# A change to a kernel

A Trainium2 kernel in Tile for eight cores. Each change is traced through the code before it is run; then its result is given, and at the end why.

## The inputs

From the reference program:

~~~python
kernel_name = 'mk_conv_preact_d2_conv_nchw384_34d6cf'
~~~

The reference program's inputs, by name, type and shape, before any split over the cores:

~~~text
x: bfloat16 [8, 384, 64, 64]
L0_conv_Wq: bfloat16 [384, 384]
L0_conv_bq: bfloat16 [384]
L0_conv_Wk: bfloat16 [384, 384]
L0_conv_bk: bfloat16 [384]
L0_conv_Wv: bfloat16 [384, 384]
L0_conv_bv: bfloat16 [384]
L0_conv_Wfc: bfloat16 [384, 384]
L0_conv_bfc: bfloat16 [384]
L1_conv_fft_filter: bfloat16 [384, 8, 5]
L1_conv_w_in: bfloat16 [384, 384]
L1_conv_w_dw: bfloat16 [384, 1, 3, 3]
L1_conv_w_out: bfloat16 [384, 192]
~~~

## The kernel

This version passes the check below.

~~~python
import numpy as np
import ml_dtypes
import concourse.bass as bass
import concourse.tile as tile
from concourse import mybir
from concourse.libnrt import (
    PhysicalAddress,
    get_dma_mask_from_physical,
    logical_to_physical_core_id,
)
DT = mybir.dt
BF = DT.bfloat16
F32 = DT.float32
AF = mybir.ActivationFunctionType
OP = mybir.AluOpType
ENG = mybir.EngineType
NP_BF = ml_dtypes.bfloat16
C = 384
NPR = 8
LANDINGS = ((0, 1, 2, 3, 4), (5, 6, 7))
PIECES = (slice(0, 2), slice(2, 3))
N_ENGINES = 8
def input_shard_spec():
    return {"x": (("core_a", "core_b", "hbm"), None, None, None)}
def _tables():
    inv = 1.0 / 10000.0 ** (np.arange(0, 192, 2, dtype=np.float64) / 192.0)
    freq = np.repeat(inv, 2)
    sign = np.concatenate([-np.ones(96), np.ones(96)])
    p = np.arange(128)
    cos = np.zeros((128, 12, 192))
    sin = np.zeros((128, 12, 192))
    for pr in range(8):
        a = (8 * pr + p // 16)[:, None] * freq[None]
        cos[:, pr], sin[:, pr] = np.cos(a), np.sin(a) * sign
    for pc in range(4):
        a = (16 * pc + p % 16)[:, None] * freq[None]
        cos[:, 8 + pc], sin[:, 8 + pc] = np.cos(a), np.sin(a) * sign
    return cos.astype(NP_BF), sin.astype(NP_BF)
def _dft():
    y, x = np.meshgrid(np.arange(8), np.arange(8), indexing="ij")
    phi = np.zeros((64, 64))
    sel = np.zeros((64, 40))
    k = 0
    for u in range(8):
        for v in range(8):
            u2, v2 = (-u) % 8, (-v) % 8
            if (u2, v2) < (u, v):
                continue
            arg = 2 * np.pi * (u * y + v * x) / 8
            waves = [np.cos(arg)] if (u2, v2) == (u, v) else [np.cos(arg), np.sin(arg)]
            for wv in waves:
                phi[k] = (wv / np.linalg.norm(wv)).ravel()
                if v <= 4 and v2 <= 4:
                    sel[k, u * 5 + v] += 0.5
                    sel[k, u2 * 5 + v2] += 0.5
                elif v <= 4:
                    sel[k, u * 5 + v] = 1.0
                else:
                    sel[k, u2 * 5 + v2] = 1.0
                k += 1
    assert k == 64
    phi2 = np.zeros((128, 128))
    for pt in range(2):
        pix = (y * 16 + pt * 8 + x).ravel()
        phi2[pt * 64 : pt * 64 + 64, pix] = phi
    sel2 = np.concatenate([sel, sel], 0)
    return phi2, sel2
def kernel(tc, ins, outs):
    nc = tc.nc
    out = outs[0]
    cos_np, sin_np = _tables()
    phi2, sel2 = _dft()
    grp = np.arange(C) // 12
    gm = (grp[:, None] == grp[None, :]).astype(NP_BF)
    const = lambda a, n: nc.inline_tensor(np.ascontiguousarray(a), name=n)
    d_cos = const(cos_np, "c_cos")
    d_sin = const(sin_np, "c_sin")
    d_mats = const(np.concatenate([phi2.T, phi2, np.eye(128), np.tile(np.eye(64), (2, 1)),
                                   np.kron(np.eye(2), np.ones((64, 64)))], 1).astype(NP_BF), "c_mats")
    d_sel = const(sel2.T.astype(NP_BF), "c_sel")
    d_gm = const(gm.reshape(3, 128, C).transpose(1, 0, 2), "c_gm")
    ov = out.rearrange("b (t p) (c h) w -> c p b t (h w)", p=128, c=8)
    from contextlib import ExitStack
    with ExitStack() as es:
        P = lambda name, bufs, **kw: es.enter_context(tc.tile_pool(name=name, bufs=bufs, **kw))
        PSUM = bass.MemoryType.PSUM
        pers = P("pers", 1)
        psum = P("psum", 5, space=PSUM)
        nc.scalar.preload_act_table_set("natural_log_exp_and_others")
        xr = [pers.tile([128, 3, 512], BF, name=f"x_{i}") for i in range(NPR)]
        mats = pers.tile([128, 4 * 128 + 64], BF, name="mats")
        FWD, INV, IDN = (mats[:, i * 128 : (i + 1) * 128] for i in range(3))
        ID64 = mats[:, 384:448]
        HB = mats[:, 448:576]
        gmt = pers.tile([128, 3, C], BF, name="gmt")
        wT = {n: pers.tile([128, 3, C], BF, name=f"wT_{n}") for n in ("in", "out")}
        warmw = pers.tile([128, 128], BF, name="warmw")
        warmx = pers.tile([128, 512], BF, name="warmx")
        H = pers.tile([128, C], F32, name="H")
        D = pers.tile([128, 27, 64], BF, name="D")
        t2 = [pers.tile([128, 66, 66], BF, name=f"t2_{t}") for t in range(3)]
        sm = lambda n, w, d=F32: pers.tile([128, w] if isinstance(w, int) else [128, *w], d, name=n)
        def bank(dtype=F32):
            return psum.tile([128, 512 if dtype == F32 else 1024], dtype, name="bank", tag="bank")
        def warm(n, rhs=None):
            ps = bank()
            for _ in range(n):
                nc.tensor.matmul(ps[:], warmw[:], (warmx if rhs is None else rhs)[:, 0:512], start=True, stop=True)
        def group_affine(st, tag, n, eps=1e-5):
            parts = sm(f"parts_{tag}", (3, 3, 2), BF)
            rest = sm(f"rest_{tag}", (3, 2))
            nc.vector.tensor_copy(parts[:, :, 0], st[:])
            nc.vector.tensor_tensor(out=rest[:], in0=st[:], in1=parts[:, :, 0], op=OP.subtract)
            nc.vector.tensor_copy(parts[:, :, 1], rest[:])
            nc.vector.tensor_tensor(out=parts[:, :, 2], in0=rest[:], in1=parts[:, :, 1], op=OP.subtract)
            g = psum.tile([128, 3, 6], F32, name="bank", tag="bank")
            for mt in range(3):
                kts = [kt for kt in range(3) if abs(kt - mt) < 2]
                for kt in kts:
                    nc.tensor.matmul(g[:, mt, :], gmt[:, kt, mt * 128 : mt * 128 + 128],
                                     parts[:, kt].rearrange("p s v -> p (s v)"), start=(kt == kts[0]), stop=(kt == kts[-1]))
            warm(5)
            gs = sm(f"gs_{tag}", (3, 2))
            nc.vector.tensor_reduce(out=gs[:], in_=g[:].rearrange("p m (s v) -> p m v s", v=2), op=OP.add,
                                    axis=mybir.AxisListType.X)
            nc.vector.tensor_scalar(out=gs[:], in0=gs[:], scalar1=1.0 / (12 * n), scalar2=None, op0=OP.mult)
            var, rs, nb = sm(f"var_{tag}", 3), sm(f"rs_{tag}", 3), sm(f"nb_{tag}", 3)
            nc.vector.tensor_tensor(out=var[:], in0=gs[:, :, 0], in1=gs[:, :, 0], op=OP.mult)
            nc.vector.tensor_tensor(out=var[:], in0=gs[:, :, 1], in1=var[:], op=OP.subtract)
            nc.vector.tensor_scalar(out=var[:], in0=var[:], scalar1=0.0, scalar2=eps, op0=OP.max, op1=OP.add)
            nc.scalar.activation(out=var[:], in_=var[:], func=AF.Ln)
            nc.scalar.activation(out=rs[:], in_=var[:], func=AF.Exp, scale=-0.5)
            nc.vector.scalar_tensor_tensor(out=nb[:], in0=gs[:, :, 0], scalar=-1.0, in1=rs[:], op0=OP.mult, op1=OP.mult)
            return rs, nb
        def to_pairs(ap):
            return ap.rearrange("p a (y x) -> p y a x", x=16)
        def rows(ap):
            return ap.rearrange("p (y a x) -> p y a x", a=4, x=16)
        es.enter_context(tc.manual_schedule(engines={ENG.PE, ENG.Activation, ENG.DVE, ENG.Pool, ENG.SP}))
        with tc.tile_pool(name="ph1", bufs=1) as ph1, tc.tile_pool(name="tmp1", bufs=2) as tmp, \
             tc.tile_pool(name="psG", bufs=1, space=PSUM) as psG:
            ld = nc.sync.dma_start
            ldT = nc.sync.dma_start_transpose
            wsrc = {"k": "L0_conv_Wk", "v": "L0_conv_Wv", "q": "L0_conv_Wq", "fc": "L0_conv_Wfc"}
            for n in wsrc:
                wT[n] = ph1.tile([128, 3, C], BF, name=f"wT_{n}")
            xv = ins["x"].rearrange("b (t p) (c h) w -> b c p t (h w)", p=128, c=8)
            row = lambda n: ins[n].rearrange("(a c) -> a c", a=1)
            cos = ph1.tile([128, 12, 192], BF, name="cos")
            sin = ph1.tile([128, 12, 192], BF, name="sin")
            bpad = ph1.tile([128, 3, C], BF, name="bpad")
            nc.gpsimd.memset(warmw[:], 0.0)
            nc.gpsimd.memset(warmx[:], 0.0)
            nc.gpsimd.memset(bpad[:], 0.0)
            wo = ph1.tile([128, 3, 192], BF, name="wo")
            fil = ph1.tile([128, 3, 40], BF, name="fil")
            wdw = ph1.tile([128, 3, 9], BF, name="wdw")
            sel = ph1.tile([40, 128], BF, name="sel")
            bfc_b = ph1.tile([128, 3], BF, name="bfc_b")
            for i in range(NPR):
                ld(out=xr[i][:], in_=xv[0, i])
            ld(out=gmt[:], in_=d_gm[:])
            ldT(out=wT["k"][:], in_=ins[wsrc["k"]][:, :])
            ld(out=bpad[0:1, 0], in_=row("L0_conv_bk"))
            ld(out=bpad[0:1, 1], in_=row("L0_conv_bv"))
            ld(out=cos[:], in_=d_cos[:])
            ld(out=sin[:], in_=d_sin[:])
            ld(out=bpad[0:1, 2], in_=row("L0_conv_bq"))
            ldT(out=wT["q"][:], in_=ins[wsrc["q"]][:, :])
            ld(out=mats[:], in_=d_mats[:])
            def late_loads():
                ld(out=bfc_b[:], in_=ins["L0_conv_bfc"].rearrange("(t p) -> p t", p=128))
                fil_v = ins["L1_conv_fft_filter"].rearrange("(q t c) u v -> q c t (u v)", q=2, t=3)
                wdw_v = ins["L1_conv_w_dw"].rearrange("(q t c) o u v -> q c t (o u v)", q=2, t=3)
                for q in range(2):
                    ld(out=fil[64 * q : 64 * q + 64], in_=fil_v[q])
                    ld(out=wdw[64 * q : 64 * q + 64], in_=wdw_v[q])
                ld(out=sel[:], in_=d_sel[:])
                ld(out=wo[:], in_=ins["L1_conv_w_out"].rearrange("(o p) c -> p o c", p=128))
                ldT(out=wT["v"][:], in_=ins[wsrc["v"]][:, :])
                ldT(out=wT["fc"][:], in_=ins[wsrc["fc"]][:, :])
                ldT(out=wT["in"][:], in_=ins["L1_conv_w_in"][:, :])
            ones = ph1.tile([128, 128], BF, name="ones")
            nc.gpsimd.memset(ones[:], 0.0)
            nc.gpsimd.memset(ones[0:1, :], 1.0)
            eps6 = ph1.tile([128, 1], F32, name="eps6")
            nc.gpsimd.memset(eps6[:], 1e-6)
            xnt = [ph1.tile([128, 12, 144], BF, name=f"xnt_{i}") for i in range(3)]
            for x_ in xnt:
                nc.gpsimd.memset(x_[:, :, 128:129], 1.0)
            GS = [ph1.tile([128, 4, 128], BF, name=f"GS_{j}") for j in range(3)]
            for g_ in GS:
                nc.gpsimd.memset(g_[:, 3, :], 0.0)
            kvT = ph1.tile([128, 3, 128], BF, name="kvT")
            nc.gpsimd.memset(kvT[:], 0.0)
            act_copy = lambda o, i: nc.scalar.copy(out=o, in_=i)
            bst = ph1.tile([128, 2, NPR, 6], F32, name="bst")
            as1 = ph1.tile([128, 2, NPR], F32, name="as1")
            for i in range(NPR):
                for t in range(2):
                    nc.vector.bn_stats(out=bst[:, t, i], in_=xr[i][:, t])
                junk = tmp.tile([128, 512], BF, name="junk")
                nc.scalar.activation(out=junk[:], in_=xr[i][:, 2], func=AF.Copy, accum_out=as1[:, 0, i : i + 1])
                junk = tmp.tile([128, 512], BF, name="junk")
                nc.scalar.activation(out=junk[:], in_=xr[i][:, 2], func=AF.Square, accum_out=as1[:, 1, i : i + 1])
                if i >= 3:
                    warm(2, xr[i][:, 0])
            st1 = sm("st1", (3, 2))
            mv = sm("mv", (2, 2))
            for t in range(2):
                nc.vector.bn_aggr(out=mv[:, t], in_=bst[:, t].rearrange("p a b -> p (a b)"))
            nc.vector.tensor_copy(st1[:, 0:2, 0], mv[:, :, 0])
            nc.vector.tensor_tensor(out=st1[:, 0:2, 1], in0=mv[:, :, 0], in1=mv[:, :, 0], op=OP.mult)
            nc.vector.tensor_tensor(out=st1[:, 0:2, 1], in0=st1[:, 0:2, 1], in1=mv[:, :, 1], op=OP.add)
            nc.vector.tensor_reduce(out=st1[:, 2, :], in_=as1[:], op=OP.add, axis=mybir.AxisListType.X)
            nc.vector.tensor_scalar(out=st1[:, 2, :], in0=st1[:, 2, :], scalar1=1.0 / 4096, scalar2=None, op0=OP.mult)
            rs1, nb1 = group_affine(st1, "1", 1)
            xn = [ph1.tile([128, 1536], BF, name=f"xn_{i}") for i in range(NPR)]
            xnv = [x_[:].rearrange("p (t a k) -> p t a k", t=3, a=4) for x_ in xn]
            phv = [x_[:].rearrange("p (a j k) -> p j a k", j=3, a=4) for x_ in xn]
            def normalise(i):
                for t in range(3):
                    nc.vector.tensor_scalar(out=to_pairs(xnv[i][:, t]), in0=rows(xr[i][:, t]),
                                            scalar1=rs1[:, t : t + 1], scalar2=nb1[:, t : t + 1],
                                            op0=OP.mult, op1=OP.add)
            normalise(0)
            G = psG.tile([128, 3, 512], F32, name="G", tag="G")
            jobs = [(n[0], int(n[1])) for n in "k0 k1 q0 k2 k3 q1 k4 k5 q2 k6 q3 k7 q4 q5 q6 q7".split()]
            st = [dict() for _ in jobs]
            def project(s):
                n, i = jobs[s]
                raw = st[s]["raw"] = tmp.tile([128, 4, C], BF, name="raw", bufs=4)
                for a in range(4):
                    ps = bank()
                    for ct in range(3):
                        nc.tensor.matmul(ps[:, 0:C], xnv[i][:, ct, a, :], wT[n][:, ct], start=(ct == 0), stop=False)
                    nc.tensor.matmul(ps[:, 0:C], ones[:], bpad[:, 0 if n == "k" else 2], start=False, stop=True)
                    nc.scalar.activation(out=raw[:, a], in_=ps[:, 0:C], func=AF.Copy, scale=0.125 if n == "q" else 1.0)
            def rope_mult(s):
                n, i = jobs[s]
                raw = st[s]["raw"]
                p1 = st[s]["p1"] = tmp.tile([128, 4, C], BF, name="p1", bufs=4)
                p2 = st[s]["p2"] = tmp.tile([128, 4, C], BF, name="p2", bufs=2)
                tabs = lambda tb: (tb[:, i].unsqueeze(1).to_broadcast([128, 4, 192]), tb[:, 8:12])
                sp = lambda ap: ap.rearrange("p a (s c) -> p a s c", s=2)
                for z in range(2):
                    zs = slice(192 * z, 192 * z + 192)
                    nc.vector.tensor_tensor(out=p1[:, :, zs], in0=raw[:, :, zs], in1=tabs(cos)[z], op=OP.mult)
                    nc.gpsimd.tensor_tensor(out=sp(p2[:, :, zs]), in0=sp(raw[:, :, zs])[:, :, ::-1, :],
                                            in1=sp(tabs(sin)[z]), op=OP.mult)
            def rope_add(s):
                p1, p2 = st[s]["p1"], st[s]["p2"]
                nc.vector.tensor_tensor(out=p1[:], in0=p1[:], in1=p2[:], op=OP.add)
            def exp(s):
                e = st[s]["e"] = tmp.tile([128, 4, C], BF, name="e", bufs=2)
                nc.scalar.activation(out=e[:], in_=st[s]["p1"][:], func=AF.Exp)
            def elu(s):
                n, i = jobs[s]
                p1, e = st[s]["p1"], st[s]["e"]
                ph = st[s]["ph"] = tmp.tile([128, 4, C], BF, name="ph", bufs=2)
                nc.vector.tensor_scalar(out=p1[:], in0=p1[:], scalar1=1.0, scalar2=None, op0=OP.add)
                nc.vector.tensor_scalar(out=e[:], in0=e[:], scalar1=1.0, scalar2=None, op0=OP.min)
                nc.vector.tensor_tensor(out=ph[:], in0=p1[:], in1=e[:], op=OP.max)
                if n == "q":
                    ldT(out=xn[i][:].rearrange("p (b k) -> p b k", k=128), in_=ph[:].rearrange("p a c -> p (a c)"))
            def consume(s):
                n, i = jobs[s]
                if n == "q":
                    return
                ph = st[s]["ph"]
                xt = xnt[i % 3][:].rearrange("p (t a) k -> p a t k", t=3)
                for a in range(4):
                    for j in range(3):
                        nc.tensor.matmul(G[:, j, 0:387], ph[:, a, 128 * j : 128 * j + 128], xt[:, a, :, 0:129],
                                         start=(i == 0 and a == 0), stop=(i == NPR - 1 and a == 3))
            def token_major(s):
                n, i = jobs[s]
                if n == "k":
                    ldT(out=xnt[i % 3][:, :, 0:128], in_=xn[i][:])
            bfc = sm("bfc", 3)
            wod = ph1.tile([128, 3, 3, 2, 64], BF, name="wod")
            def late_weights():
                nc.gpsimd.tensor_copy(bfc[:], bfc_b[:])
                for d in range(2):
                    nc.gpsimd.tensor_copy(wod[:, :, :, d, :], wo[:].rearrange("p o (t c) -> p o t c", t=3))
                for o in range(3):
                    ldT(out=wT["out"][:, :, o * 128 : o * 128 + 128], in_=wod[:, o].rearrange("p t d c -> p (t d c)"))
                nc.gpsimd.tensor_tensor(
                    out=D[:], in0=ID64.unsqueeze(1).to_broadcast([128, 27, 64]),
                    in1=wdw[:].rearrange("p t k -> p (t k)").unsqueeze(2).to_broadcast([128, 27, 64]), op=OP.mult)
                pt = bank(BF)
                for t in range(3):
                    nc.tensor.transpose(pt[0:40, t * 128 : t * 128 + 128], fil[:, t], IDN)
                filT = ph1.tile([40, C], BF, name="filT")
                act_copy(filT[:], pt[0:40, 0:C])
                ps = bank()
                nc.tensor.matmul(ps[:, 0:C], sel[:], filT[:], start=True, stop=True)
                act_copy(H[:], ps[:, 0:C])
            def borders():
                for t in range(3):
                    nc.gpsimd.memset(t2[t][:, 0, :], 0.0)
                    nc.gpsimd.memset(t2[t][:, 65, :], 0.0)
                    nc.gpsimd.memset(t2[t][:, 1:65, 0:1], 0.0)
                    nc.gpsimd.memset(t2[t][:, 1:65, 65:66], 0.0)
            ksum = sm("ksum", 3)
            KSB = ph1.tile([128, 3, 128], BF, name="KSB")
            GT = [ph1.tile([128, 4, 128], BF, name=f"GT_{j}") for j in range(3)]
            MT = [ph1.tile([128, C], BF, name=f"MT_{j}") for j in range(3)]
            def kv_evacuate():
                for j in range(3):
                    src = G[:, j, 0:387].rearrange("p (t k) -> p t k", t=3)[:, :, 0:128]
                    if j == 1:
                        act_copy(GS[j][:, 0:3], src)
                    else:
                        nc.vector.tensor_copy(GS[j][:, 0:3], src)
                    nc.vector.tensor_copy(GS[j][:, 3, 0:1], G[:, j, 128:129])
                nc.vector.tensor_copy(ksum[:], G[:, :, 128])
                for j in range(3):
                    nc.vector.tensor_scalar(out=KSB[:, j], in0=HB, scalar1=ksum[:, j : j + 1], scalar2=None, op0=OP.mult)
            def kv_transpose():
                for j in range(3):
                    pt = bank(BF)
                    for t in range(4):
                        nc.tensor.transpose(pt[:, 128 * t : 128 * t + 128], GS[j][:, t], IDN)
                    act_copy(GT[j][:], pt[:, 0:512].rearrange("p (t d) -> p t d", t=4))
            def kv_project():
                ps = bank()
                for j in range(3):
                    for t in range(4):
                        w = wT["v"][:, t] if t < 3 else bpad[:, 1]
                        nc.tensor.matmul(ps[:, 128 * j : 128 * j + 128], w[:, 128 * j : 128 * j + 128], GT[j][:, t],
                                         start=(t == 0), stop=(t == 3))
                for h in range(2):
                    hs = slice(64 * h, 64 * h + 64)
                    nc.vector.tensor_copy(kvT[hs, :, hs], ps[hs, 0:C].rearrange("p (j d) -> p j d", j=3)[:, :, hs])
            def kv_out():
                for j in range(3):
                    ps = bank()
                    nc.tensor.matmul(ps[:, 0:C], kvT[:, j], wT["fc"][:, j], start=True, stop=True)
                    act_copy(MT[j][:], ps[:, 0:C])
            s12 = sm("s12", (3, 2, NPR))
            s1, s2 = s12[:, :, 0], s12[:, :, 1]
            us = [None] * NPR
            rr = [None] * NPR
            def norm(i):
                z = psG.tile([128, 3, 512], F32, name="G", tag="G")
                for j in range(3):
                    nc.tensor.matmul(z[:, j], KSB[:, j], phv[i][:, j], start=True, stop=True)
                ln = tmp.tile([128, 3, 512], F32, name="ln", bufs=1)
                nc.scalar.activation(out=ln[:], in_=z[:], func=AF.Ln, bias=eps6[:])
                rr[i] = tmp.tile([128, 3, 512], BF, name="r", bufs=3)
                nc.scalar.activation(out=rr[i][:], in_=ln[:], func=AF.Exp, scale=-1.0)
            def scale(i):
                us[i] = tmp.tile([128, 3, 512], BF, name="u", bufs=3)
                eng = nc.vector if i < 2 else nc.gpsimd
                eng.tensor_tensor(out=us[i][:].rearrange("p j (a k) -> p j a k", a=4), in0=phv[i],
                                        in1=rr[i][:].rearrange("p j (a k) -> p j a k", a=4), op=OP.mult)
            def fc(i):
                for o in range(3):
                    ps = bank()
                    for j in range(3):
                        nc.tensor.matmul(ps[:], MT[j][:, o * 128 : o * 128 + 128],
                                         us[i][:, j].rearrange("p (a y x) -> p y a x", a=4, x=16),
                                         start=(j == 0), stop=(j == 2))
                    nc.vector.scalar_tensor_tensor(out=xr[i][:, o], in0=ps[:], scalar=bfc[:, o : o + 1], in1=xr[i][:, o],
                                                   op0=OP.add, op1=OP.add, accum_out=s1[:, o, i : i + 1])
            def square(i):
                for o in range(3):
                    junk = tmp.tile([128, 512], BF, name="junk")
                    if o < (2 if i == NPR - 1 else 1):
                        nc.scalar.activation(out=junk[:], in_=xr[i][:, o], func=AF.Square, accum_out=s2[:, o, i : i + 1])
                    else:
                        nc.vector.scalar_tensor_tensor(out=junk[:], in0=xr[i][:, o], scalar=1.0, in1=xr[i][:, o],
                                                       op0=OP.mult, op1=OP.mult, accum_out=s2[:, o, i : i + 1])
            ns = len(jobs)
            at = lambda f, s: f(s) if 0 <= s < ns else None
            at8 = lambda f, s: f(s) if 0 <= s < NPR else None
            KV = jobs.index(("k", NPR - 1)) + 4
            for s in range(KV + NPR + 3):
                t = s - KV - 1
                if s < ns and jobs[s][0] == "k" and jobs[s][1] + 1 < NPR:
                    normalise(jobs[s][1] + 1)
                at(token_major, s - 2)
                if t == 0:
                    kv_transpose()
                at8(norm, t)
                if t == 0:
                    kv_project()
                at(rope_add, s - 2)
                at(exp, s - 2)
                at(rope_mult, s - 1)
                at(consume, s - 4)
                if s == KV:
                    kv_evacuate()
                if t == 0:
                    kv_out()
                at(project, s)
                at8(scale, t)
                i = t - 1 if t < 3 else t - 2 if t > 3 else -1
                at8(fc, i)
                at8(square, i)
                at(elu, s - 3)
                if s == 0:
                    late_loads()
                if s == 5:
                    late_weights()
                if s == KV - 2:
                    borders()
            st2 = sm("st2", (3, 2))
            nc.vector.tensor_reduce(out=st2[:], in_=s12[:], op=OP.add, axis=mybir.AxisListType.X)
            rs2, nb2 = group_affine(st2, "2", 4096)
            nc.scalar.preload_act_table_set("gelu_and_others")
        with tc.tile_pool(name="ph2", bufs=1) as ph2, tc.tile_pool(name="tmp2", bufs=2) as tmp, \
             tc.tile_pool(name="psum2", bufs=3, space=PSUM) as psum2:
            turn = [0]
            def bank():
                turn[0] += 1
                pool = psum2 if turn[0] % 8 < 3 else psum
                return pool.tile([128, 512], F32, name="bank", tag="bank")
            xn2 = [None] * NPR
            tfs = [[None] * 4 for _ in range(NPR)]
            gs = [None] * NPR
            def normalise2(i):
                xn2[i] = tmp.tile([128, 3, 4, 128], BF, name="xn2")
                for t in range(3):
                    nc.vector.tensor_scalar(out=to_pairs(xn2[i][:, t]), in0=rows(xr[i][:, t]),
                                            scalar1=rs2[:, t : t + 1], scalar2=nb2[:, t : t + 1],
                                            op0=OP.mult, op1=OP.add)
            tts = [None] * NPR
            def project_in(i, a):
                ps = bank()
                for ct in range(3):
                    nc.tensor.matmul(ps[:, 0:C], xn2[i][:, ct, a, :], wT["in"][:, ct].rearrange("p (q t c) -> p t q c", q=2, t=3),
                                     start=(ct == 0), stop=(ct == 2))
                tt = tts[i][a] = tmp.tile([128, C], BF, name="tt", bufs=5)
                nc.scalar.copy(out=tt[:], in_=ps[:, 0:C])
            def fourier(i, a):
                ps = bank()
                nc.tensor.matmul(ps[:, 0:C], FWD, tts[i][a][:], start=True, stop=True)
                tf = tfs[i][a] = tmp.tile([128, C], BF, name="tf", bufs=8)
                nc.vector.tensor_tensor(out=tf[:], in0=ps[:, 0:C], in1=H[:], op=OP.mult)
            def forward(i):
                tts[i] = [None] * 4
                for a in range(3):
                    project_in(i, a)
                fourier(i, 0)
                project_in(i, 3)
                for a in range(1, 4):
                    fourier(i, a)
            def inverse(i):
                ps = [bank() for _ in range(3)]
                for a in range(4):
                    for t in range(3):
                        nc.tensor.matmul(ps[t][:, a * 128 : a * 128 + 128], tfs[i][a][:, t * 128 : t * 128 + 128], INV,
                                         start=True, stop=True)
                for t in range(3):
                    nc.scalar.copy(out=t2[t][:, 1 + 8 * i : 9 + 8 * i, 1:65].rearrange("p y (a x) -> p y a x", a=4),
                                   in_=ps[t][:].rearrange("p (a y x) -> p y a x", a=4, x=16))
            def depthwise(i):
                g1 = tmp.tile([128, 3, 256], BF, name="g1")
                g = gs[i] = tmp.tile([128, 3, 256], BF, name="g")
                for ts in ((0, 1), (2,)):
                    ps = [bank(), bank()]
                    for k, t in enumerate(ts):
                        for tap in range(9):
                            dy, dx = tap // 3, tap % 3
                            for q in range(2):
                                for j in range(2):
                                    y0 = 8 * i + 4 * j + dy
                                    nc.tensor.matmul(
                                        ps[q][64 * j : 64 * j + 64, 256 * k : 256 * k + 256],
                                        D[64 * q : 64 * q + 64, 9 * t + tap, :],
                                        t2[t][64 * q : 64 * q + 64, y0 : y0 + 4, dx : dx + 64],
                                        start=(tap == 0), stop=(tap == 8), tile_position=(64 * q, 64 * j))
                    n = len(ts)
                    pv = lambda q: ps[q][:, 0 : 256 * n].rearrange("p (t f) -> p t f", t=n)
                    sl = slice(ts[0], ts[0] + n)
                    nc.scalar.activation(out=g1[:, sl], in_=pv(0), func=AF.Gelu)
                    nc.vector.tensor_tensor(out=g[:, sl], in0=pv(1), in1=g1[:, sl], op=OP.mult)
            def project_out(i):
                for os in ((0, 1), (2,)):
                    ps = [bank(), bank()]
                    for k, o in enumerate(os):
                        for t in range(3):
                            for j in range(2):
                                nc.tensor.matmul(ps[j][:, 256 * k : 256 * k + 256],
                                                 wT["out"][64 * j : 64 * j + 64, t, o * 128 : o * 128 + 128],
                                                 gs[i][64 * j : 64 * j + 64, t], start=(t == 0), stop=(t == 2),
                                                 tile_position=(64 * j, 0))
                    n = len(os)
                    sl = slice(os[0], os[0] + n)
                    for j in range(2):
                        js = slice(256 * j, 256 * j + 256)
                        nc.vector.tensor_tensor(out=xr[i][:, sl, js],
                                                in0=ps[j][:, 0 : 256 * n].rearrange("p (t f) -> p t f", t=n),
                                                in1=xr[i][:, sl, js], op=OP.add)
            at8 = lambda f, s: f(s) if 0 <= s < NPR else None
            normalise2(0)
            for s in range(-1, NPR + 1):
                at8(inverse, s)
                at8(depthwise, s - 1)
                at8(normalise2, s + 2)
                at8(forward, s + 1)
                at8(project_out, s - 1)
            for chunks in LANDINGS:
                parts = [(c, sl) for c in chunks for sl in PIECES]
                land = [ph2.tile([128, 7, len(range(3)[sl]), 512], BF, name=f"land_{sl.start}", bufs=5) for c, sl in parts]
                every = [l[:, s] for l in land for s in range(7)]
                with tc.collective(replica_groups=[list(range(8))], shared_outs=every, sems=len(parts),
                                   stream=f"chunk{chunks[0]}") as cc:
                    for arm in tc.SwitchCoreId([ENG.Pool, ENG.SP], n=256):
                        rank = arm.logical % 8
                        if rank == 0:
                            cc.wait_entry_barrier(synchronizes=every)
                            for k, (c, sl) in enumerate(parts):
                                nc.sync.dma_start(out=ov[c][:, 0, sl], in_=xr[c][:, sl])
                                cc.wait_inc(cc.sems[k], 7 * N_ENGINES, acquire=[land[k][:, s] for s in range(7)])
                                for j, t in enumerate(range(3)[sl]):
                                    nc.sync.dma_start(out=ov[c][:, 1:8, t], in_=land[k][:, :, j])
                        else:
                            me = logical_to_physical_core_id(arm.logical, arm.node_id_4, trn_type="TRN2")
                            root = logical_to_physical_core_id(arm.logical - rank, arm.node_id_4, trn_type="TRN2")
                            mask = get_dma_mask_from_physical(me, root)
                            bits = [e for e in range(16) if mask >> e & 1][:N_ENGINES]
                            pa = PhysicalAddress.from_phys(root, node_id=arm.node_id_4)
                            for k, (c, sl) in enumerate(parts):
                                cc.remote_dma(land[k][:, rank - 1], xr[c][:, sl], remote_sem=cc.sems[k], pid=pa.pnc,
                                              routing_id=pa.rid, dma_engine_mask=sum(1 << e for e in bits))
~~~

## The check

Each version is built for the chip and then run in the instruction-level simulator with its race detector on. The run must end, and the outputs must be finite and agree with the reference within bounds. A version can fail by a data race, a semaphore race, a deadlock, NaN or inf, wrong values, a read of memory that it has not written, or a refusal by the build. The simulator fills memory that was never written with NaN and refuses most reads of bytes that still belong to an earlier tile. Tile gives a tile its slot at its first write; tiles of one tag take their slots in the order in which the code first writes them, while other ready work may be reordered; a deadlock over slots is found when the kernel is built.

## Change 1, to the kernel above

~~~diff
--- before.py
+++ after.py
@@ -18,7 +18,6 @@
 C = 384
 NPR = 8
 LANDINGS = ((0, 1, 2, 3, 4), (5, 6, 7))
-PIECES = (slice(0, 2), slice(2, 3))
 N_ENGINES = 8
 def input_shard_spec():
     return {"x": (("core_a", "core_b", "hbm"), None, None, None)}
@@ -79,7 +78,7 @@
                                    np.kron(np.eye(2), np.ones((64, 64)))], 1).astype(NP_BF), "c_mats")
     d_sel = const(sel2.T.astype(NP_BF), "c_sel")
     d_gm = const(gm.reshape(3, 128, C).transpose(1, 0, 2), "c_gm")
-    ov = out.rearrange("b (t p) (c h) w -> c p b t (h w)", p=128, c=8)
+    ov = out.rearrange("b (t p) h w -> p b t (h w)", p=128)
     from contextlib import ExitStack
     with ExitStack() as es:
         P = lambda name, bufs, **kw: es.enter_context(tc.tile_pool(name=name, bufs=bufs, **kw))
@@ -352,7 +351,7 @@
                 nc.scalar.activation(out=rr[i][:], in_=ln[:], func=AF.Exp, scale=-1.0)
             def scale(i):
                 us[i] = tmp.tile([128, 3, 512], BF, name="u", bufs=3)
-                eng = nc.vector if i < 2 else nc.gpsimd
+                eng = nc.gpsimd if 2 <= i < 6 else nc.vector
                 eng.tensor_tensor(out=us[i][:].rearrange("p j (a k) -> p j a k", a=4), in0=phv[i],
                                         in1=rr[i][:].rearrange("p j (a k) -> p j a k", a=4), op=OP.mult)
             def fc(i):
@@ -411,7 +410,7 @@
             rs2, nb2 = group_affine(st2, "2", 4096)
             nc.scalar.preload_act_table_set("gelu_and_others")
         with tc.tile_pool(name="ph2", bufs=1) as ph2, tc.tile_pool(name="tmp2", bufs=2) as tmp, \
-             tc.tile_pool(name="psum2", bufs=3, space=PSUM) as psum2:
+             tc.tile_pool(name="x2p", bufs=1) as x2p, tc.tile_pool(name="psum2", bufs=3, space=PSUM) as psum2:
             turn = [0]
             def bank():
                 turn[0] += 1
@@ -456,55 +455,82 @@
                 for t in range(3):
                     nc.scalar.copy(out=t2[t][:, 1 + 8 * i : 9 + 8 * i, 1:65].rearrange("p y (a x) -> p y a x", a=4),
                                    in_=ps[t][:].rearrange("p (a y x) -> p y a x", a=4, x=16))
+            def halves(i):
+                if i == 0:
+                    return (0, 3), 4, (0, 1)
+                if i == NPR - 1:
+                    return (54, 59), 5, (1, 0)
+                return (8 * i - 1, 8 * i + 3), 4, (0, 0)
+            first_row = lambda i: max(8 * i - 1, 0)
+            n_rows = lambda i: 7 if i == 0 else 9 if i == NPR - 1 else 8
+            groups = lambda i: ((0,), (1,), (2,)) if i == NPR - 1 else ((0, 1), (2,))
+            x2 = [None] * NPR
             def depthwise(i):
-                g1 = tmp.tile([128, 3, 256], BF, name="g1")
-                g = gs[i] = tmp.tile([128, 3, 256], BF, name="g")
-                for ts in ((0, 1), (2,)):
+                starts, n, _ = halves(i)
+                f = 64 * n
+                g1 = tmp.tile([128, 3, f], BF, name="g1", tag="g1", padded_shape=[128, 3, 320], bufs=1)
+                g = gs[i] = tmp.tile([128, 3, f], BF, name="g", tag="g", padded_shape=[128, 3, 320])
+                for ts in groups(i):
                     ps = [bank(), bank()]
                     for k, t in enumerate(ts):
                         for tap in range(9):
                             dy, dx = tap // 3, tap % 3
                             for q in range(2):
                                 for j in range(2):
-                                    y0 = 8 * i + 4 * j + dy
+                                    y0 = starts[j] + dy
                                     nc.tensor.matmul(
-                                        ps[q][64 * j : 64 * j + 64, 256 * k : 256 * k + 256],
+                                        ps[q][64 * j : 64 * j + 64, f * k : f * k + f],
                                         D[64 * q : 64 * q + 64, 9 * t + tap, :],
-                                        t2[t][64 * q : 64 * q + 64, y0 : y0 + 4, dx : dx + 64],
+                                        t2[t][64 * q : 64 * q + 64, y0 : y0 + n, dx : dx + 64],
                                         start=(tap == 0), stop=(tap == 8), tile_position=(64 * q, 64 * j))
-                    n = len(ts)
-                    pv = lambda q: ps[q][:, 0 : 256 * n].rearrange("p (t f) -> p t f", t=n)
-                    sl = slice(ts[0], ts[0] + n)
+                    m = len(ts)
+                    pv = lambda q: ps[q][:, 0 : f * m].rearrange("p (t f) -> p t f", t=m)
+                    sl = slice(ts[0], ts[0] + m)
                     nc.scalar.activation(out=g1[:, sl], in_=pv(0), func=AF.Gelu)
                     nc.vector.tensor_tensor(out=g[:, sl], in0=pv(1), in1=g1[:, sl], op=OP.mult)
             def project_out(i):
-                for os in ((0, 1), (2,)):
+                starts, n, skip = halves(i)
+                f = 64 * n
+                r0 = first_row(i)
+                x2[i] = xr[i - 1] if n_rows(i) == 8 else x2p.tile([128, 3, 64 * n_rows(i)], BF, name=f"x2_{i}")
+                for os in groups(i):
                     ps = [bank(), bank()]
                     for k, o in enumerate(os):
                         for t in range(3):
                             for j in range(2):
-                                nc.tensor.matmul(ps[j][:, 256 * k : 256 * k + 256],
+                                nc.tensor.matmul(ps[j][:, f * k : f * k + f],
                                                  wT["out"][64 * j : 64 * j + 64, t, o * 128 : o * 128 + 128],
                                                  gs[i][64 * j : 64 * j + 64, t], start=(t == 0), stop=(t == 2),
                                                  tile_position=(64 * j, 0))
-                    n = len(os)
-                    sl = slice(os[0], os[0] + n)
+                    m = len(os)
+                    sl = slice(os[0], os[0] + m)
                     for j in range(2):
-                        js = slice(256 * j, 256 * j + 256)
-                        nc.vector.tensor_tensor(out=xr[i][:, sl, js],
-                                                in0=ps[j][:, 0 : 256 * n].rearrange("p (t f) -> p t f", t=n),
-                                                in1=xr[i][:, sl, js], op=OP.add)
+                        lo, hi = starts[j] + skip[j], starts[j] + n
+                        cuts = [lo] + [r for r in range(lo + 1, hi) if r % 8 == 0] + [hi]
+                        for a, b in zip(cuts, cuts[1:]):
+                            px = ps[j][:, 0 : f * m].rearrange("p (t f) -> p t f", t=m)
+                            c = a // 8
+                            nc.vector.tensor_tensor(
+                                out=x2[i][:, sl, 64 * (a - r0) : 64 * (b - r0)],
+                                in0=px[:, :, 64 * (a - starts[j]) : 64 * (b - starts[j])],
+                                in1=xr[c][:, sl, 64 * (a - 8 * c) : 64 * (b - 8 * c)], op=OP.add)
             at8 = lambda f, s: f(s) if 0 <= s < NPR else None
             normalise2(0)
-            for s in range(-1, NPR + 1):
+            for s in range(-1, NPR):
                 at8(inverse, s)
-                at8(depthwise, s - 1)
+                at8(depthwise, s)
                 at8(normalise2, s + 2)
                 at8(forward, s + 1)
-                at8(project_out, s - 1)
+                at8(project_out, s)
             for chunks in LANDINGS:
-                parts = [(c, sl) for c in chunks for sl in PIECES]
-                land = [ph2.tile([128, 7, len(range(3)[sl]), 512], BF, name=f"land_{sl.start}", bufs=5) for c, sl in parts]
+                parts = [(c, t) for c in chunks for t in range(3)]
+                land = []
+                for c, t in parts:
+                    n = 64 * n_rows(c)
+                    if n_rows(c) == 8:
+                        land.append(ph2.tile([128, 7, n], BF, name=f"land_{t}", bufs=4))
+                    else:
+                        land.append(ph2.tile([128, 7, n], BF, name=f"edge_{t}", tag=f"edge_{t}", padded_shape=[128, 7, 576]))
                 every = [l[:, s] for l in land for s in range(7)]
                 with tc.collective(replica_groups=[list(range(8))], shared_outs=every, sems=len(parts),
                                    stream=f"chunk{chunks[0]}") as cc:
@@ -512,17 +538,17 @@
                         rank = arm.logical % 8
                         if rank == 0:
                             cc.wait_entry_barrier(synchronizes=every)
-                            for k, (c, sl) in enumerate(parts):
-                                nc.sync.dma_start(out=ov[c][:, 0, sl], in_=xr[c][:, sl])
+                            for k, (c, t) in enumerate(parts):
+                                px = slice(64 * first_row(c), 64 * (first_row(c) + n_rows(c)))
+                                nc.sync.dma_start(out=ov[:, 0, t, px], in_=x2[c][:, t])
                                 cc.wait_inc(cc.sems[k], 7 * N_ENGINES, acquire=[land[k][:, s] for s in range(7)])
-                                for j, t in enumerate(range(3)[sl]):
-                                    nc.sync.dma_start(out=ov[c][:, 1:8, t], in_=land[k][:, :, j])
+                                nc.sync.dma_start(out=ov[:, 1:8, t, px], in_=land[k][:])
                         else:
                             me = logical_to_physical_core_id(arm.logical, arm.node_id_4, trn_type="TRN2")
                             root = logical_to_physical_core_id(arm.logical - rank, arm.node_id_4, trn_type="TRN2")
                             mask = get_dma_mask_from_physical(me, root)
                             bits = [e for e in range(16) if mask >> e & 1][:N_ENGINES]
                             pa = PhysicalAddress.from_phys(root, node_id=arm.node_id_4)
-                            for k, (c, sl) in enumerate(parts):
-                                cc.remote_dma(land[k][:, rank - 1], xr[c][:, sl], remote_sem=cc.sems[k], pid=pa.pnc,
+                            for k, (c, t) in enumerate(parts):
+                                cc.remote_dma(land[k][:, rank - 1], x2[c][:, t], remote_sem=cc.sems[k], pid=pa.pnc,
                                               routing_id=pa.rid, dma_engine_mask=sum(1 << e for e in bits))
~~~

### Trace

1. The hunks, in order.
 - `PIECES` is deleted. `ov` becomes `p b t (h w)` with no chunk axis.
 - `scale`: chunks 6 and 7 move from Pool to DVE (tags `u`, `r`).
 - A pool `x2p` is added in phase 2.
 - `halves`, `first_row`, `n_rows`, `groups`, `x2` are new. `depthwise` uses row starts `starts[j]` and width `f`; `g1` goes to one buffer; `g`/`g1` are padded to 320.
 - `project_out` writes `x2[i]`, which is `xr[i - 1]` for the eight-row chunks.
 - The loop runs `depthwise(s)` and `project_out(s)` in trip s, ending at s=7.
 - Landing tiles become one per (chunk, t): `land_t` with 4 buffers, `edge_t` with 1. Semaphores are 15 and 9. The DMAs use `px` slices and `x2`.

2. Names. `PIECES` was used in the `parts` and `land` lines only, and both are rewritten. `x2`, `first_row` and `n_rows` are defined in the same `with` block before the landing code. `ov[c]` no longer occurs.

3. `scale`. Can DVE now stall in a cycle? At t=6, DVE runs `scale(6)` before the adds of `fc(4)`. It waits for `rr[6]` from ACT, which waits for PE's `norm(6)`; PE issues that before `fc(4)`. `r` has three buffers, so r(6) takes the slot of r(3), read by Pool's `scale(3)`. u(6) takes the slot of u(3), read by `fc(3)` at t=5. ACT reaches `norm(6)` after `square(3)`, which needs DVE's `fc(3)` adds, earlier in DVE's order. At t=7 the same holds, with `square(4)` and `fc(4)` behind it. `phv[7]` comes from `elu(q7)` at s=18, t=2. Every edge points backwards. The operands are bf16 SBUF tiles, legal on DVE.

4. Row coverage of `depthwise`. `inverse(i)` writes `t2` rows 8i+1 to 8i+8. Does `depthwise(i)`, now in the same trip, read a row that comes later?
 - i=0: starts 0 and 3, n=4; the last row read is 3+2+3=8, just written. Row 0 is the border.
 - i=3: starts 23 and 27; rows 23 to 32, and `inverse(3)` wrote 25 to 32.
 - i=7: starts 54 and 59, n=5; the last is 59+2+4=65, zeroed by `borders`.
 No row is read ahead of its writer.

5. PSUM. For i<7, f=256 and two t fill 512 fp32 columns, one bank. For i=7, f=320 and each group has one t, so k=0 and 320 columns fit. Row tiles stay in separate banks: q picks `ps[q]`, and in `project_out` j picks `ps[j]`. Could `start` of k=1 damage k=0? Each 9-tap (or 3-t) group is complete before the next k begins in that quadrant; the Trainium skill's page on PSUM says that `first_mm` clears only bits, not data, so the finished sums survive.

6. Slots in the new order. PE runs `inverse(s)`, `depthwise(s)`, `forward(s+1)`, `project_out(s)`. PE waits inside the trip for ACT's `t2` copies, which need only the finished inverse banks. ACT's Gelu into g1(s) waits for DVE's multiply of g1(s-1), which comes from the previous trip; one buffer suffices. g(s) reuses the slot of g(s-2), read by `project_out(s-2)`. tf for s+1 displaces tf for s-1, read by `inverse(s-1)`. xn2(s+2) displaces xn2(s), read by `forward(s)` in trip s-1. The eight banks rotate 3/5, with at most three open together, and each reader follows its writer without needing a later bank. Chunk 7's six banks per stage drain in pairs. No cycle arises.

7. `project_out` by hand.
 - i=0: pieces 0–4 and 4–7 (row 3 of the second half skipped, offset 64). The writes cover x2 columns 0–256 and 256–448, exactly 448.
 - i=3: r0=23, cuts 23, 24, 27. Piece one writes columns 0–64 of `xr[2]` and reads columns 448–512 of `xr[2]`; piece two writes 64–256 from `xr[3]` columns 0–192; the j=1 piece writes 256–512 from `xr[3]` columns 192–448.
 - i=7: cuts 55, 56, 59, then 59–64; the PSUM offset of row 55 is 64*(55-54)=64; x2 columns end at 576.
 All columns are written, with the matching PSUM and residual rows.

8. In-place hazard: does the j=1 write over columns 448–512 of `xr[i-1]` destroy row 7 before it is used? The read is the first piece for the same `sl`, traced earlier, and Tile records this write-after-read. Rows 0–6 of `xr[i-1]` were consumed by `project_out(i-1)`, and `normalise2(i-1)` ran two trips before that. `xr[6]` is overwritten by nobody, since x2[7] is its own tile, so its row 7 is intact for i=7.

9. Output and landing. The rows are 7+6*8+9=64, starting 0, 7, 15, ..., 47, 55; the `px` slices tile the image without overlap. `ov[:, 0, t, px]` is [128, n] and `x2[c][:, t]` is [128, n]; `ov[:, 1:8, t, px]` matches [128, 7, n].

10. Semaphores. Each part has its own semaphore; seven senders with 8 engines give 56 = `7 * N_ENGINES`. Both arms walk the same `parts`, so k agrees. The total of 24 is up from 16; how the collective helper allocates them is not printed, nor how many are left of the 256 on the core, of which some are reserved.

11. Landing reuse. Landing one holds edge chunk 0 and `land_t` chunks 1–4, four slots. Landing two places chunks 5 and 6 in the first two of these and chunk 7 in the edge slot. Can a remote write of landing two overtake the root's reads of landing one? `tc.collective` names the new tiles in `shared_outs=every`, and their slots depend on the earlier tiles' release. The padded shape [128, 7, 576] makes 448 and 576 share one slot size.

12. Space. Persistent tiles come to about 66.4 KB (xr 24576, t2 about 26200, the rest about 15600). Landing: 12*7168+3*8064=110208. tmp2: 6144+3840+6144+1920+3840=21888. x2p: 2688+3456=6144. The total is about 204.6 KB against about 212,800 bytes, leaving some 8 KB.

13. Weighing. The riskiest access is the in-place write of `x2[i] = xr[i - 1]`; it closes on the piece reading `xr[c]` row 7 being traced before the overwriting piece, on the same engine. Left over are the helpers' treatment of `padded_shape` and of 15 semaphores, neither with a visible fault. The forecast is that the version passes.

Verdict before the run: it passes the check (chance of passing: 86 in 100).

### Result

The version passed the check.

## Why change 1 passed

A near version deadlocked:

~~~text
concourse.bass_interp.DeadlockException: Deadlock detected!
Tile x2_2293 (needed by I-2308, InstTensorTensor from kernel.py::513) is waiting for a slot of tag 'x2' (without tag= or offset=, a tile's tag is its name) of pool 'x2p' (bufs=3); all of that tag's slots are held by x2_1668, x2_1875, x2_2084.
Tile bank_2343 (needed by I-2346, InstMatmult from kernel.py::481) is waiting for a slot of tag 'bank' (without tag= or offset=, a tile's tag is its name) of pool 'psum2' (bufs=3); all of that tag's slots are held by bank_2294, bank_2295, bank_2342.
If the tiles on a line above must be live at the same time, raise bufs= for their tag or give some of them another tag.
[cut]
~~~

From that version to this one:

~~~diff
--- before.py
+++ after.py
@@ -411,5 +411,5 @@
             nc.scalar.preload_act_table_set("gelu_and_others")
         with tc.tile_pool(name="ph2", bufs=1) as ph2, tc.tile_pool(name="tmp2", bufs=2) as tmp, \
-             tc.tile_pool(name="x2p", bufs=3) as x2p, tc.tile_pool(name="psum2", bufs=3, space=PSUM) as psum2:
+             tc.tile_pool(name="x2p", bufs=1) as x2p, tc.tile_pool(name="psum2", bufs=3, space=PSUM) as psum2:
             turn = [0]
             def bank():
@@ -493,5 +493,5 @@
                 f = 64 * n
                 r0 = first_row(i)
-                x2[i] = x2p.tile([128, 3, 64 * n_rows(i)], BF, name="x2", tag="x2", padded_shape=[128, 3, 576], bufs=3)
+                x2[i] = xr[i - 1] if n_rows(i) == 8 else x2p.tile([128, 3, 64 * n_rows(i)], BF, name=f"x2_{i}")
                 for os in groups(i):
                     ps = [bank(), bank()]
~~~

The riskiest place is the lifetime of `x2`. Every `x2[i]` is written in the chunk loop, but it is first read by `in_=x2[c][:, t]` or `cc.remote_dma(...)`, which come in the `LANDINGS` loop after all eight chunks.

The near version took all eight from one tag with `bufs=3`. Its message shows `x2_2293` waiting for a slot while `x2_1668`, `x2_1875` and `x2_2084` hold all three. The holders can be released only by the first landing's collective, later in the program, and that collective also sends the fourth and fifth tiles (`LANDINGS` begins with chunks 0 to 4), so the fourth tile waits for ever. The stuck `bank_2343` is likely a consequence, since the blocked `InstTensorTensor` no longer drains its bank. The deciding rule, that a tile needs a free slot of its tag, comes from the message.

Here `x2[i] = xr[i - 1] if n_rows(i) == 8` needs no new slot for chunks 1 to 6, and `x2_0` and `x2_7` have separate names, hence separate tags, each written for one chunk.

The alias is sound: `project_out(i)` reads columns 448–512 of `xr[i - 1]` in the first j=0 piece, before the j=1 piece overwrites 256–512. Rows 0–6 were used by `project_out(i - 1)`. `xr[6]` and `xr[7]` are never `x2` targets.

The trace in hindsight. The forecast was right. Steps 7 and 8 decide it for values: rows, columns and the order of the read before the overwrite recount correctly. No step asked how long `x2` must live; step 12 only adds its bytes, so the slot danger shown by the near version was avoided in the code but not examined in the trace.

Step 2 is false in "used in the `parts` and `land` lines only": `PIECES` is read only in the `parts` line; `land` iterates over `parts`. Nothing follows from it.

Step 11 leaves reuse of the landing slots to `shared_outs=every` and the unprinted helper, and steps 10 and 13 leave semaphore allocation and `padded_shape` open. The simulator run settles the order of accesses in the landing reuse for the check, not for a chip.

To carry over. When results are kept for sends that come after a loop, count the tiles of each tag still unsent at each new first write. If an older buffer is reused instead, check that its last read comes before the overwrite.
